# A change to a kernel

A Trainium2 kernel in raw Bass. Each change is traced through the code before it is run; then its result is given, and at the end why.

## The inputs

The reference program's inputs, by name, type and shape:

~~~text
L0_attn_hidden_states: float32 [2, 512, 256]
L0_attn_Wq: float32 [256, 256]
L0_attn_Wk: float32 [256, 256]
L0_attn_Wv: float32 [256, 256]
L0_attn_Wo: float32 [256, 256]
L0_attn_o_norm_w: float32 [16]
L0_ffn_gate_w: float32 [256, 8]
L0_ffn_w_gate: float32 [8, 256, 176]
L0_ffn_w_up: float32 [8, 256, 176]
L0_ffn_w_down: float32 [8, 176, 256]
L0_ffn_sw_gate: float32 [256, 352]
L0_ffn_sw_up: float32 [256, 352]
L0_ffn_sw_down: float32 [352, 256]
L1_attn_Wl: float32 [256, 320]
L1_attn_bl: float32 [320]
L1_attn_Wr: float32 [256, 320]
L1_attn_br: float32 [320]
L1_attn_conv_w: float32 [4, 1, 320]
L1_attn_conv_b: float32 [320]
L1_attn_Wa: float32 [320, 320]
L1_attn_ba: float32 [320]
L1_attn_Wi: float32 [320, 320]
L1_attn_bi: float32 [320]
L1_attn_lam: float32 [320]
L1_attn_Wo: float32 [320, 256]
L1_attn_bo: float32 [256]
L1_ffn_select_weight: float32 [8, 256, 8]
L1_ffn_select_mean_diff: float32 [8, 256]
L1_ffn_imp_center: float32 [8]
L1_ffn_imp_slope: float32 [8]
L1_ffn_lora_update: float32 [8, 256, 8]
L1_ffn_lora_degen: float32 [8, 256, 8]
L1_ffn_bias_w: float32 [8, 256]
L1_ffn_debias_w: float32 [8, 256]
~~~

## The kernel

This version passes the check below. Parts that the changes do not touch are left out, as marked.

~~~python
from contextlib import ExitStack
import numpy as np
import concourse.bass as bass
from concourse import mybir
ALU = mybir.AluOpType
ACT = mybir.ActivationFunctionType
AX = mybir.AxisListType
F32 = mybir.dt.float32
F32R = mybir.dt.float32r
BF16 = mybir.dt.bfloat16
P = 128
B, S, D = 2, 512, 256
T = B * S // P
TB = S // P
KD = D // P
LN_EPS = 1e-5
NEG = -1e30
H, DH, BLK, TOPK = 16, 16, 32, 4
NBLK = S // BLK
GATE_ROW = NBLK + TOPK
HG = 4
NG = H // HG
RMS_EPS = 1e-6
E, EK, EH, SH = 8, 2, 176, 352
ECH = E * EH // P
SCH = -(-SH // P)
CH = ECH + SCH
EROW = E + 8 - EK
HALVES = 2
STEPS = HALVES * CH
SENT, SENT_TEST = 3e38, 1e38
STACK = [(0, 0), (0, 1), (1, 0), (1, 1), (0, 2), (2, 0)]
R_BIAS = len(STACK) * DH
R_MAX = R_BIAS + NBLK
R_ALL = R_MAX + 3
SLOTS = 4
HID = 320
HT = -(-HID // P)
HP = HT * P
TAPS = 4
N_SEL, S_SEL, H_SEL = 8, 8, 8
FW = N_SEL * S_SEL + N_SEL * H_SEL + N_SEL
OW = N_SEL * H_SEL + N_SEL
def unit_loads(g):
    heads = list(range(HG * g, HG * g + HG))
    loads = [(0, heads), (1, heads[:2]), (1, heads[2:])]
    loads += [(i, [h]) for i in (2, 3) for h in heads]
    return loads
LOADS = len(unit_loads(0))
def exp_loads(g):
    heads = list(range(HG * g, HG * g + HG))
    loads = [(j, [h]) for j in (0, 1) for h in heads]
    return loads + [(2, heads[:2]), (2, heads[2:]), (3, heads)]
LAST_LOAD = [max(r for r, (j, _) in enumerate(exp_loads(0)) if j == tile) for tile in range(TB)]
PREP_SLOT = [0, 8]
GATE_SLOT = [6, 14]
SELECT_SLOTS = [[6, 8, 10], [17, 21, 25]]
BIAS_SLOT = [12, 28]
A_SLOT = 16
PASS_SLOTS = B * NG * LOADS // 2
MAX_SLOTS = [A_SLOT + PASS_SLOTS // B, A_SLOT + PASS_SLOTS]
B_SLOT = A_SLOT + PASS_SLOTS
SUM_SLOT = [[B_SLOT + (w * LOADS + r) // 2 + 1 for r in LAST_LOAD] for w in range(B * NG)]
OUT_SLOT = [next(q for q in range(v[-1] + 1, v[-1] + 4) if q % SLOTS >= 2) for v in SUM_SLOT]
SLOT_END = OUT_SLOT[-1] + 1
WO_STEP = 6
DVE_STEP = B_SLOT // SLOTS
YTH_STEP = (B_SLOT + PASS_SLOTS // 2) // SLOTS + 2
def out_unit(q, lag):
    return OUT_SLOT.index(q - lag) if q - lag in OUT_SLOT else None
def spread(ap, axis, n):
    v = ap.unsqueeze(axis)
    shape = list(v.shape)
    shape[axis] = n
    return v.broadcast_to(shape)
class Mem:
    def __init__(self, nc, ctx):
        self.nc, self.ctx = nc, ctx
    def sb(self, name, shape, dt=F32):
        return self.ctx.enter_context(self.nc.sbuf_tensor(name, shape, dt))
    def ps(self, name, dt=F32):
        return self.ctx.enter_context(self.nc.psum_tensor(name, [P, 2048 // (4 if dt == F32 else 2)], dt))
    def sem(self, name):
        return self.ctx.enter_context(self.nc.semaphore(name))
def chain(eng, sem):
    done = [0]
    def link(ins):
        done[0] += 1
        ins.then_inc(sem, 1)
        eng.wait_ge(sem, done[0])
    return link
def split_matmul(pe, out, l_hi, l_lo, r_hi, r_lo, start, stop, skip=False):
    pe.matmul(out, l_hi, r_hi, start=start, stop=False, skip_group_check=skip)
    pe.matmul(out, l_hi, r_lo, start=False, stop=False, skip_group_check=skip)
    return pe.matmul(out, l_lo, r_hi, start=False, stop=stop, skip_group_check=skip)
def layer0(nc, a, x1, cst):
    ctx = ExitStack()
    with ctx:
# ... lines 99 to 109 left out
        QS = m.sb("QS", [P, H, T * P], BF16)
        KS = m.sb("KS", [P, H, T * P], BF16)
        V = m.sb("V", [P, T, H, 32])
# ... lines 113 to 120 left out
        combT = m.sb("combT", [64, T * P], BF16)
        wr = m.sb("wr", [P, 2, 3, 256])
        wh = m.sb("wh", [P, 3, 3, 256], F32R)
        wl = m.sb("wl", [P, 3, 3, 256], F32R)
        gates = m.sb("gates", [P, TB - 1, H, GATE_ROW])
# ... lines 126 to 135 left out
        X = early.sb("X", [P, 4, 512])
# ... lines 137 to 160 left out
        PT = m.sb("PT", [P, 8, 512])
# ... lines 162 to 171 left out
        parts_dram = nc.dram_tensor("parts_dram", (B, 2, 3, D, S), BF16, kind="Internal").ap()
        bias_dram = nc.dram_tensor("bias_dram", (B, D, S), BF16, kind="Internal").ap()
        max_dram = nc.dram_tensor("max_dram", (B, 3 * H, S), BF16, kind="Internal").ap()
# ... lines 175 to 192 left out
        e_in, e_out, comb_ready, combT_ready, combT_read = (
            m.sem(n) for n in ("e_in", "e_out", "comb_ready", "combT_ready", "combT_read"))
        w_in = [m.sem("w_in0"), m.sem("w_in1")]
        wh_ready, wl_ready = m.sem("wh_ready"), m.sem("wl_ready")
        G_ready, U_ready, th_ready, G_read, g_ready, gh_ready, gl_ready, down_done = (
            m.sem(n) for n in ("G_ready", "U_ready", "th_ready", "G_read", "g_ready", "gh_ready", "gl_ready",
                               "down_done"))
        y_read = m.sem("y_read")
        A_ready, A_read, max_ready, maxT_ready, maxT_read, max_out = (
# ... lines 202 to 208 left out
        def tokens(t, n=1):
            return slice(t * P, (t + n) * P)
        def unit_of(u):
            return u // (NG * TB), (u // TB) % NG, u % TB
# ... lines 213 to 230 left out
            def stack_bias(b):
                sp.wait_ge(biasT_read, b + 1)
                sp.dma_start(bias_dram[b].rearrange("(f p) t -> p f t", p=P),
                             biasT[:, :, :]).then_inc(bias_out, 16)
                sp.wait_ge(bias_out, 16 * (b + 1))
                sp.dma_start(QS[R_BIAS:R_MAX, :, b * S:(b + 1) * S],
                             bias_dram[b].rearrange("(h n) t -> n h t", n=NBLK)).then_inc(q_stacked[b], 16)
# ... lines 238 to 255 left out
            def stack_maxima(b):
                sp.wait_ge(maxT_read, b + 1)
                sp.dma_start(max_dram[b], msT[:, b, :]).then_inc(max_out, 16)
                sp.wait_ge(max_out, 16 * (b + 1))
                sp.dma_start(QS[R_MAX:R_ALL, :, b * S:(b + 1) * S],
                             max_dram[b].rearrange("(l h) t -> l h t", l=3)).then_inc(q_stacked[b], 16)
# ... lines 262 to 271 left out
        def _(pool):
# ... lines 273 to 286 left out
            def split_chunk(s):
                pool.wait_ge(wh_ready, s + 1)
                if s >= 3:
                    pool.wait_ge(down_done, s - 2)
                pool.tensor_tensor(wl[:, s % 3, :, :], wr[:, s % 2, :, :], wh[:, s % 3, :, :].bitcast(F32),
                                   ALU.subtract).then_inc(wl_ready, 1)
            def inverse_roots(w):
                pool.wait_ge(rms_in, w + 1)
                pool.tensor_tensor(small[:, 2, :, :], small[:, 1, :, :],
                                   mhalf[:, 0:TB * HG].rearrange("p (i h) -> p i h", h=HG), ALU.pow).then_inc(rms_out, 1)
            def slot(q):
                for b in range(B):
                    if PREP_SLOT[b] < q <= PREP_SLOT[b] + 4:
                        n = 4 * b + q - PREP_SLOT[b] - 1
                        pool.wait_ge(M_ready, n + 1)
                        pool.wait_ge(R1_ready, n + 1)
                        if n >= 4:
                            pool.wait_ge(parts_out[n % 4], 16)
                        pool.tensor_tensor(parts[n % 4][:, 2, :], R1[:, n % 2, :], parts[n % 4][:, 1, :],
                                           ALU.subtract).then_inc(L_ready, 1)
            split_chunk(0)
            for t in range(T):
                pool.wait_ge(qk_read, t + 1)
                pool.tensor_tensor(qkr[:, t, :], rot_a[:, t % 2, :], rot_b[:, t % 2, :],
                                   ALU.add).then_inc(rope_ready, 1)
            for s in range(STEPS):
                if s + 1 < STEPS:
                    split_chunk(s + 1)
                slot(s * SLOTS)
                slot(s * SLOTS + 1)
                pool.wait_ge(gh_ready, s + 1)
                if s >= 2:
                    pool.wait_ge(down_done, s - 1)
                pool.tensor_tensor(gl[:, s % 2, :], gb[:, :], gh[:, s % 2, :].bitcast(F32),
                                   ALU.subtract).then_inc(gl_ready, 1)
# ... lines 322 to 327 left out
                for q in range(s * SLOTS, (s + 1) * SLOTS):
                    if out_unit(q, 3) is not None:
                        inverse_roots(out_unit(q, 3))
            if OUT_SLOT[-1] + 3 >= STEPS * SLOTS:
                inverse_roots(B * NG - 1)
            pool.wait_ge(x_again, 16)
# ... lines 334 to 339 left out
        def _(act):
            def load_chunk(s):
                if s >= 2:
                    act.wait_ge(wh_ready, s - 1)
                    act.wait_ge(wl_ready, s - 1)
                act.dma_start(wr[:, s % 2, :, :], a["w_chunks"][s % CH]).then_inc(w_in[s % 2], 16)
            load_chunk(0)
            load_chunk(1)
# ... lines 348 to 353 left out
            def values(t):
                act.wait_ge(vg_ready, t + 1)
                act.wait_ge(init_done, 1)
                vg = bank[6 + t % 2]
                act.copy(V[:, t, :, 0:DH], vg[:, 0:D].rearrange("p (h d) -> p h d", d=DH))
                act.copy(lg[:, t, :], vg[:, D:D + E]).then_inc(vg_read, 1)
            def split_chunk(s):
                act.wait_ge(w_in[s % 2], 16 * (s // 2 + 1))
                if s >= 3:
                    act.wait_ge(down_done, s - 2)
                act.copy(wh[:, s % 3, :, :], wr[:, s % 2, :, :]).then_inc(wh_ready, 1)
            def bias_rows(b):
                act.wait_ge(biasT_ready, b + 1)
                if b:
                    act.wait_ge(bias_out, 16)
                act.copy(biasT[:, :, :].rearrange("p f t -> p (f t)"), bank_b[2][:, :]).then_inc(biasT_read, 1)
# ... lines 370 to 374 left out
            def half_silu(n):
                act.wait_ge(PV_done, NG * TB)
                act.wait_ge(y_read, 2 * (n + 1))
                act.activation(yth[:, n * TB:(n + 1) * TB, :], y[:, n * TB:(n + 1) * TB, :], ACT.Tanh,
                               scale=0.5).then_inc(yth_ready, 1)
            def slot(q):
                for b in range(B):
                    if PREP_SLOT[b] <= q < PREP_SLOT[b] + 4:
                        k = q - PREP_SLOT[b]
                        n = 4 * b + k
                        act.wait_ge(qkT_ready, n + 1)
                        if b:
                            act.wait_ge(gate_ready, 1)
                            act.wait_ge(kmb_ready, 2)
                            act.wait_ge(R1_ready, 4)
                        act.copy(X[:, k, :], bank[n % 2][:, :]).then_inc(X_ready, 1)
                        if n >= 4:
                            act.wait_ge(parts_out[n % 4], 16)
                        act.wait_ge(X_ready, n + 1)
                        act.copy(parts[n % 4][:, 0, :], X[:, k, :]).then_inc(H_ready, 1)
                    if PREP_SLOT[b] < q <= PREP_SLOT[b] + 4:
                        n = 4 * b + q - PREP_SLOT[b] - 1
                        act.wait_ge(R1_ready, n + 1)
                        act.copy(parts[n % 4][:, 1, :], R1[:, n % 2, :]).then_inc(M_ready, 1)
                    if q == BIAS_SLOT[b]:
                        bias_rows(b)
                    if q == MAX_SLOTS[b] + 1:
                        act.wait_ge(maxT_ready, b + 1)
                        act.copy(msT[:, b, :], bank_b[2][0:48, 0:512]).then_inc(maxT_read, 1)
                if not B_SLOT <= q < B_SLOT + PASS_SLOTS:
                    return
                if q == B_SLOT:
                    act.wait_ge(wol_ready, 1)
                for k in (2 * (q - B_SLOT), 2 * (q - B_SLOT) + 1):
                    j, heads = exp_loads(0)[k % LOADS]
                    n = (S - j * P) * len(heads)
                    act.wait_ge(B_ready, k + 1)
                    if k >= 8:
                        act.wait_ge(PV_done, (k - 8) // LOADS * TB + exp_loads(0)[(k - 8) % LOADS][0] + 1)
                    act.activation(PT[:, k % 8, 0:n], bank[k % 2][:, 0:n], ACT.Exp,
                                   scale=float(DH) ** -0.5).then_inc(P_ready, 1)
            for s in range(STEPS):
                act.wait_ge(G_ready, s + 1)
                if s >= 1:
# ... lines 419 to 423 left out
                slot(s * SLOTS)
                if s < DVE_STEP:
                    split_chunk(s + 1)
                if s + 2 < STEPS:
                    load_chunk(s + 2)
                slot(s * SLOTS + 1)
                if s < DVE_STEP:
                    act.wait_ge(g_ready, s + 1)
                    if s >= 2:
                        act.wait_ge(down_done, s - 1)
                    act.copy(gh[:, s % 2, :], gb[:, :]).then_inc(gh_ready, 1)
                slot(s * SLOTS + 2)
# ... lines 436 to 439 left out
                if s == YTH_STEP:
                    half_silu(0)
            for q in range(STEPS * SLOTS, SLOT_END):
                slot(q)
            half_silu(1)
            for n in range(2 * B):
                act.wait_ge(onT_ready, n + 1)
                act.copy(xh[:, n % 2, (n // 2) * S:(n // 2 + 1) * S], bank[n][:, :]).then_inc(onh_ready, 1)
        @block.vector
        def _(dve):
            link = chain(dve, dve_step)
            for b in range(B):
                dve.wait_ge(x_in[b], 16)
                for t in range(b * TB, (b + 1) * TB):
                    ins = dve.bn_stats(st[:, t, :], x[:, t, :])
                link(ins)
                for t in range(b * TB, (b + 1) * TB):
                    ins = dve.bn_aggr(mv[:, t, :], st[:, t, :])
                link(ins)
                tb = slice(b * TB, (b + 1) * TB)
                dve.tensor_scalar(ve[:, tb], mv[:, tb, 1], LN_EPS, None, ALU.add).then_inc(var_ready, 1)
            for b in range(B):
                dve.wait_ge(rstd_ready, b + 1)
                for t in range(b * TB, (b + 1) * TB):
                    dve.tensor_scalar(xn[:, t, :], x[:, t, :], mv[:, t, 0:1], rstd[:, t:t + 1],
                                      ALU.subtract, ALU.mult).then_inc(xn_ready, 1)
            for n in range(2 * B):
                b, c = n // 2, n % 2
                dve.wait_ge(xh_ready, n + 1)
                dve.tensor_tensor(xl[:, c, b * S:(b + 1) * S], bank[n][:, :],
                                  xh[:, c, b * S:(b + 1) * S].bitcast(F32), ALU.subtract).then_inc(xl_ready, 1)
            dve.wait_ge(sem_const, 16 * 9)
            def rotate(t):
                i = t % TB
                dve.wait_ge(qk_ready, t + 1)
                if t >= 2:
                    dve.wait_ge(rope_ready, t - 1)
                qk = bank[4 + t % 2][:, :].rearrange("p (h s e) -> p h s e", s=2, e=DH // 2)
                rb = rot_b[:, t % 2, :].rearrange("p (h s e) -> p h s e", s=2, e=DH // 2)
                dve.tensor_tensor(rot_a[:, t % 2, :].rearrange("p (h d) -> p h d", d=DH),
                                  bank[4 + t % 2][:, :].rearrange("p (h d) -> p h d", d=DH),
                                  spread(cos[:, i, :], 1, 2 * H), ALU.mult)
                dve.tensor_tensor(rb[:, :, 0, :], qk[:, :, 1, :], spread(sin[:, i, 0:DH // 2], 1, 2 * H), ALU.mult)
                dve.tensor_tensor(rb[:, :, 1, :], qk[:, :, 0, :], spread(sin[:, i, DH // 2:DH], 1, 2 * H),
                                  ALU.mult).then_inc(qk_read, 1)
            def key_means_and_rest(b, k):
                n = 4 * b + k
                dve.wait_ge(X_ready, n + 1)
                dve.wait_ge(H_ready, n + 1)
                if n >= 2:
                    dve.wait_ge(L_ready, n - 1)
                else:
                    dve.wait_ge(rope_ready, T)
                dve.tensor_tensor(R1[:, n % 2, :], X[:, k, :], parts[n % 4][:, 0, :],
                                  ALU.subtract).then_inc(R1_ready, 1)
                if k >= 2:
                    w = 2 * b + k - 2
                    link(dve.tensor_reduce(km[:, w, :], X[:, k, :].rearrange("p (n e) -> p n e", e=BLK),
                                           AX.X, ALU.add))
                    dve.scalar_tensor_tensor(out=kmb[:, w, :, :], in0=spread(km[:, w, :], 1, 8),
                                             scalar=1.0 / BLK, in1=headmask[:, :, :], op0=ALU.mult,
                                             op1=ALU.mult).then_inc(kmb_ready, 1)
            def gates_in(b):
                for i in range(1, TB):
                    dve.wait_ge(gate_ready, b + 1)
                    dve.wait_ge(init_done, 1)
                    if b:
                        dve.wait_ge(bias_ready, TB)
                    o = (i - 1) % 2 * H * NBLK
                    dve.tensor_tensor(gates[:, i - 1, :, 0:NBLK],
                                      bank[(i - 1) // 2][:, o:o + H * NBLK].rearrange("p (h n) -> p h n", n=NBLK),
                                      spread(gate_add[:, i, :], 1, H), ALU.add).then_inc(gate_read, 1)
            def select(t):
                b, i = t // TB, t % TB
                if i == 0:
                    dve.tensor_copy(bias[:, t, :, :], spread(future[:, :], 1, H)).then_inc(bias_ready, 1)
                    return
                dve.wait_ge(gate_read, b * (TB - 1) + i)
                dve.wait_ge(bias_ready, t)
                for h in range(H):
                    ins = dve.max(top[:, h, :], gates[:, i - 1, h, :])
                link(ins)
                for h in range(H):
                    ins = dve.match_replace(picked[:, h, :], top[:, h, :], gates[:, i - 1, h, :], SENT)
                link(ins)
                dve.tensor_scalar(bias[:, t, :, :], picked[:, :, 0:NBLK], SENT_TEST, NEG, ALU.is_lt,
                                  ALU.mult).then_inc(bias_ready, 1)
            def router_in():
                dve.wait_ge(vg_read, T)
                link(dve.tensor_reduce(rm[:, 0, :], lg[:, :, :], AX.X, ALU.max))
                dve.tensor_tensor(rt[:, 0, :, :], lg[:, :, :], spread(rm[:, 0, :], 2, E), ALU.subtract).then_inc(e_in, 1)
            def router_out():
                dve.wait_ge(e_out, 1)
                dve.wait_ge(init_done, 1)
                link(dve.tensor_reduce(rm[:, 1, :], rt[:, 1, :, :], AX.X, ALU.add))
                link(dve.reciprocal(rm[:, 2, :], rm[:, 1, :]))
                link(dve.tensor_tensor(sc[:, :, 0:E], rt[:, 1, :, :], spread(rm[:, 2, :], 2, E), ALU.mult))
                for t in range(T):
                    ins = dve.max(rtop[:, t, :], sc[:, t, :])
                link(ins)
                for t in range(T):
                    ins = dve.match_replace(rpick[:, t, :], rtop[:, t, :], sc[:, t, :], SENT)
                link(ins)
                link(dve.scalar_tensor_tensor(out=rt[:, 2, :, :], in0=rpick[:, :, 0:E], scalar=SENT_TEST,
                                              in1=sc[:, :, 0:E], op0=ALU.is_ge, op1=ALU.mult))
                link(dve.tensor_copy(cs[:, :, 0:E], rt[:, 2, :, :]))
                link(dve.tensor_tensor(rt[:, 3, :, :], rt[:, 2, :, :], cs[:, :, 0:E], ALU.subtract))
                link(dve.tensor_copy(cs[:, :, E:2 * E], rt[:, 3, :, :]))
                dve.tensor_tensor(cs[:, :, 2 * E:3 * E], rt[:, 3, :, :], cs[:, :, E:2 * E],
                                  ALU.subtract).then_inc(comb_ready, 1)
            def head_maxima(k):
                b, g = k // (NG * LOADS), k // LOADS % NG
                i, heads = unit_loads(g)[k % LOADS]
                n = (i + 1) * P
                dve.wait_ge(A_ready, k + 1)
                dve.tensor_reduce(mx[:, b * TB + i, heads[0]:heads[-1] + 1],
                                  bank[k % 2][:, 0:len(heads) * n].rearrange("p (h n) -> p h n", n=n),
                                  AX.X, ALU.max).then_inc(A_read, 1)
            def maxima_parts(b):
                tb = slice(b * TB, (b + 1) * TB)
                dve.wait_ge(A_read, (b + 1) * NG * LOADS)
                link(dve.tensor_scalar(mr[:, 0, :, :], mx[:, tb, :], -1.0, None, ALU.mult))
                link(dve.tensor_copy(ms[:, tb, 0, :], mr[:, 0, :, :]))
                link(dve.tensor_tensor(mr[:, 1, :, :], mr[:, 0, :, :], ms[:, tb, 0, :], ALU.subtract))
                link(dve.tensor_copy(ms[:, tb, 1, :], mr[:, 1, :, :]))
                dve.tensor_tensor(ms[:, tb, 2, :], mr[:, 1, :, :], ms[:, tb, 1, :],
                                  ALU.subtract).then_inc(max_ready, 1)
            def out_rows(w):
                dve.wait_ge(PV_done, (w + 1) * TB)
                if w >= 1:
                    dve.wait_ge(oTT_ready, w)
                dve.tensor_copy(oT[:, :], bank[2][:, :]).then_inc(oT_ready, 1)
            def out_tokens(w):
                b, g = w // NG, w % NG
                dve.wait_ge(oTT_ready, w + 1)
                dve.tensor_copy(ob[:, b * TB:(b + 1) * TB, g * HG:(g + 1) * HG, :],
                                bank[5][:, :].rearrange("p (i h d) -> p i h d", i=TB, d=32)[:, :, :, 0:DH + 1]
                                ).then_inc(ob_ready, 1)
            def heads_of(w):
                b, g = w // NG, w % NG
                return slice(b * TB, (b + 1) * TB), slice(g * HG, (g + 1) * HG)
            def rms_sums(w):
                tb, hs = heads_of(w)
                o, l = ob[:, tb, hs, 0:DH], ob[:, tb, hs, DH]
                dve.wait_ge(ob_ready, w + 1)
                if w:
                    dve.wait_ge(on_ready, w)
                link(dve.tensor_tensor(sq, o, o, ALU.mult))
                link(dve.tensor_reduce(small[:, 0, :, :], sq, AX.X, ALU.add))
                link(dve.tensor_tensor(small[:, 1, :, :], l, l, ALU.mult))
                link(dve.scalar_tensor_tensor(out=small[:, 0, :, :], in0=small[:, 1, :, :], scalar=DH * RMS_EPS,
                                              in1=small[:, 0, :, :], op0=ALU.mult, op1=ALU.add))
                dve.tensor_scalar(small[:, 1, :, :], small[:, 0, :, :], 1.0 / DH, None, ALU.mult).then_inc(rms_in, 1)
            def rms_scale(w):
                tb, hs = heads_of(w)
                dve.wait_ge(rms_out, w + 1)
                link(dve.tensor_tensor(sq, ob[:, tb, hs, 0:DH], spread(small[:, 2, :, :], 3, DH), ALU.mult))
                dve.tensor_tensor(xn[:, tb, hs.start * DH:hs.stop * DH].rearrange("p t (h d) -> p t h d", d=DH), sq,
                                  onorm[:, :].unsqueeze(1).unsqueeze(1).broadcast_to([P, TB, HG, DH]),
                                  ALU.mult).then_inc(on_ready, 1)
            def slot(q):
                for b in range(B):
                    if PREP_SLOT[b] <= q < PREP_SLOT[b] + 4:
                        key_means_and_rest(b, q - PREP_SLOT[b])
                    if q == GATE_SLOT[b]:
                        gates_in(b)
                    for i in range(1, TB):
                        if q == SELECT_SLOTS[b][i - 1]:
                            if i == 1:
                                select(b * TB)
                            select(b * TB + i)
                if A_SLOT <= q < A_SLOT + PASS_SLOTS:
                    for k in (2 * (q - A_SLOT), 2 * (q - A_SLOT) + 1):
                        head_maxima(k)
                for b in range(B):
                    if q + 1 == MAX_SLOTS[b]:
                        maxima_parts(b)
                for w in range(B * NG):
                    if q == SUM_SLOT[w][-1]:
                        out_rows(w)
                if out_unit(q, 0) is not None:
                    out_tokens(out_unit(q, 0))
                if out_unit(q, 2) is not None:
                    rms_sums(out_unit(q, 2))
                if out_unit(q, 4) is not None:
                    rms_scale(out_unit(q, 4))
            def take_y(n):
                dve.wait_ge(down_done, (n + 1) * CH)
                for k in range(2):
                    dve.tensor_copy(y[:, n * TB + 2 * k:n * TB + 2 * k + 2, :],
                                    bank[6 + k][:, :].rearrange("p (t d) -> p t d", d=D)).then_inc(y_read, 1)
            def silu_y(n):
                dve.wait_ge(yth_ready, n + 1)
                half = y[:, n * TB:(n + 1) * TB, :]
                link(dve.scalar_tensor_tensor(out=half, in0=yth[:, n * TB:(n + 1) * TB, :], scalar=1.0, in1=half,
                                              op0=ALU.add, op1=ALU.mult))
            for t in range(T):
                rotate(t)
            router_in()
            router_out()
            for s in range(STEPS):
                c = s % CH
                dve.wait_ge(th_ready, s + 1)
                if s >= 1:
                    dve.wait_ge(g_ready, s)
                dve.scalar_tensor_tensor(out=s2[:, :], in0=th[:, :], scalar=1.0, in1=bank[3][:, :],
                                         op0=ALU.add, op1=ALU.mult).then_inc(G_read, 1)
                slot(s * SLOTS)
                dve.wait_ge(U_ready, s + 1)
                dve.wait_ge(G_read, s + 1)
                if s >= 1:
                    dve.wait_ge(gh_ready, s)
                    dve.wait_ge(gl_ready, s)
                if c < ECH:
                    link(dve.scalar_tensor_tensor(out=uv[:, :], in0=s2[:, :], scalar=0.5, in1=bank[4][:, :],
                                                  op0=ALU.mult, op1=ALU.mult))
                    dve.tensor_tensor(gb[:, :], uv[:, :], bank[5][:, :], ALU.mult).then_inc(g_ready, 1)
                else:
                    dve.scalar_tensor_tensor(out=gb[:, :], in0=s2[:, :], scalar=0.5, in1=bank[4][:, :],
                                             op0=ALU.mult, op1=ALU.mult).then_inc(g_ready, 1)
                if s >= DVE_STEP:
                    dve.wait_ge(g_ready, s + 1)
                    dve.wait_ge(down_done, s - 1)
                    dve.tensor_copy(gh[:, s % 2, :], gb[:, :]).then_inc(gh_ready, 1)
                    if s + 1 < STEPS:
                        dve.wait_ge(w_in[(s + 1) % 2], 16 * ((s + 1) // 2 + 1))
                        dve.tensor_copy(wh[:, (s + 1) % 3, :, :], wr[:, (s + 1) % 2, :, :]).then_inc(wh_ready, 1)
                for q in range(s * SLOTS + 1, (s + 1) * SLOTS):
                    slot(q)
                if s == CH:
                    take_y(0)
                if s == YTH_STEP + 1:
                    silu_y(0)
            take_y(1)
            for q in range(STEPS * SLOTS, SLOT_END):
                slot(q)
            if OUT_SLOT[-1] + 2 >= max(SLOT_END, STEPS * SLOTS):
                rms_sums(B * NG - 1)
            if OUT_SLOT[-1] + 4 >= max(SLOT_END, STEPS * SLOTS):
                rms_scale(B * NG - 1)
            for n in range(2 * B):
                dve.wait_ge(onh_ready, n + 1)
                part = (slice(None), n % 2, slice((n // 2) * S, (n // 2 + 1) * S))
                dve.tensor_tensor(xl[part], bank[n][:, :], xh[part].bitcast(F32), ALU.subtract).then_inc(onl_ready, 1)
            silu_y(1)
            for n in range(T // 2):
                pair = slice(2 * n, 2 * n + 2)
                dve.wait_ge(s_ready, n + 1)
                dve.scalar_tensor_tensor(out=y[:, pair, :], in0=y[:, pair, :], scalar=0.5,
                                         in1=bank[4 + n % 2][:, :].rearrange("p (t d) -> p t d", d=D),
                                         op0=ALU.mult, op1=ALU.mult).then_inc(gated_ready, 1)
        @block.tensor
        def _(pe):
            pe.wait_ge(cst["ident_in"], 16)
            for n in range(2 * B):
                b, c = n // 2, n % 2
                for i in range(TB):
                    pe.wait_ge(xn_ready, b * TB + i + 1)
                    ins = pe.transpose(bank[n][:, i * P:(i + 1) * P], xn[:, b * TB + i, c * P:(c + 1) * P], ident[:, :])
                ins.then_inc(xT_ready, 1)
            pe.wait_ge(wph_ready, 1)
            pe.wait_ge(wpl_ready, 1)
            def project(t):
                pe.wait_ge(xl_ready, 2 * (t // TB + 1))
                if t >= 2:
                    pe.wait_ge(qk_read, t - 1)
                    pe.wait_ge(vg_read, t - 1)
                for c in range(KD):
                    ins = split_matmul(pe, bank[4 + t % 2][:, :], xh[:, c, tokens(t)], xl[:, c, tokens(t)],
                                       wp_h[:, c, 0:512], wp_l[:, c, 0:512], c == 0, c == KD - 1)
                ins.then_inc(qk_ready, 1)
                for c in range(KD):
                    ins = split_matmul(pe, bank[6 + t % 2][:, 0:264], xh[:, c, tokens(t)], xl[:, c, tokens(t)],
                                       wp_h[:, c, 512:776], wp_l[:, c, 512:776], c == 0, c == KD - 1)
                ins.then_inc(vg_ready, 1)
            def transpose_qk(b, k):
                n = 4 * b + k
                if k == 0:
                    pe.wait_ge(rope_ready, (b + 1) * TB)
                if b and k < 2:
                    pe.wait_ge(gate_read, TB - 1)
                if n >= 2:
                    pe.wait_ge(X_ready, n - 1)
                for i in range(TB):
                    ins = pe.transpose(bank[n % 2][:, i * P:(i + 1) * P], qkr[:, b * TB + i, k * P:(k + 1) * P],
                                       ident[:, :])
                ins.then_inc(qkT_ready, 1)
            def block_gates(b):
                pe.wait_ge(kmb_ready, 2 * (b + 1))
                pe.wait_ge(X_ready, 4 * (b + 1))
                for i in range(1, TB):
                    for f in range(2):
                        o = (i - 1) % 2 * H * NBLK + f * P
                        ins = pe.matmul(bank[(i - 1) // 2][:, o:o + P], X[:, f, i * P:(i + 1) * P],
                                        kmb[:, 2 * b + f, :, :], start=True, stop=True)
                ins.then_inc(gate_ready, 1)
            def transpose_bias(b):
                pe.wait_ge(bias_ready, (b + 1) * TB)
                if b:
                    pe.wait_ge(biasT_read, 1)
                for f in range(2):
                    for i in range(TB):
                        ins = pe.transpose(bank_b[2][:, f * 512 + i * P:f * 512 + (i + 1) * P],
                                           bias[:, b * TB + i, f * 8:(f + 1) * 8, :], ident_b[:, :])
                ins.then_inc(biasT_ready, 1)
            def transpose_comb():
                pe.wait_ge(sem_const, 16 * 9)
                pe.wait_ge(comb_ready, 1)
                for t in range(T):
                    ins = pe.transpose(bank_b[6][0:64, t * P:(t + 1) * P], cs[:, t, :], ident_b[:, :])
                ins.then_inc(combT_ready, 1)
                pe.wait_ge(combT_read, 1)
            for t in range(T):
                project(t)
            pe.wait_ge(xl_ready, 2 * B)
            pe.wait_ge(qk_read, T)
            pe.wait_ge(vg_read, T)
            def scores_by_query(k):
                b, g, r = k // (NG * LOADS), k // LOADS % NG, k % LOADS
                if g == 0 and r == 0:
                    pe.wait_ge(q_stacked[b], 16 * (len(STACK) + 1))
                    pe.wait_ge(k_stacked[b], 16 * len(STACK))
                    pe.wait_ge(kconst_ready, 16)
                i, heads = unit_loads(g)[r]
                n = (i + 1) * P
                if k < 2:
                    pe.wait_ge(gate_read, B * (TB - 1))
                else:
                    pe.wait_ge(A_read, k - 1)
                for o, h in enumerate(heads):
                    out = bank[k % 2][:, o * n:(o + 1) * n]
                    pe.matmul(out, QS[0:R_MAX, h, b * S + i * P:b * S + (i + 1) * P],
                              KS[0:R_MAX, h, b * S:b * S + n], start=True, stop=False)
                    ins = pe.matmul(out[:, n - P:n], ident_b[:, :], tri[:, 0, :], start=False, stop=True)
                ins.then_inc(A_ready, 1)
            def scores_by_key(k):
                w, r = k // LOADS, k % LOADS
                b = w // NG
                j, heads = exp_loads(w % NG)[r]
                n = S - j * P
                if w % NG == 0 and r == 0:
                    pe.wait_ge(q_stacked[b], 16 * (len(STACK) + 2))
                if k == 0:
                    pe.wait_ge(A_read, B * NG * LOADS)
                if k >= 2:
                    pe.wait_ge(P_ready, k - 1)
                for o, h in enumerate(heads):
                    out = bank[k % 2][:, o * n:(o + 1) * n]
                    pe.matmul(out, KS[0:R_ALL, h, b * S + j * P:b * S + (j + 1) * P],
                              QS[0:R_ALL, h, b * S + j * P:(b + 1) * S], start=True, stop=False)
                    ins = pe.matmul(out[:, 0:P], ident_b[:, :], tri[:, 1, :], start=False, stop=True)
                ins.then_inc(B_ready, 1)
            def transpose_maxima(b):
                pe.wait_ge(max_ready, b + 1)
                pe.wait_ge(biasT_read, 2)
                for i in range(TB):
                    ins = pe.transpose(bank_b[2][0:48, i * P:(i + 1) * P],
                                       ms[:, b * TB + i, :, :].rearrange("p l h -> p (l h)"), ident_b[:, :])
                ins.then_inc(maxT_ready, 1)
            def values_sum(u):
                b, g, j = unit_of(u)
                q = u // TB
                pe.wait_ge(P_ready, q * LOADS + LAST_LOAD[j] + 1)
                if j == 0 and q >= 1:
                    pe.wait_ge(oT_ready, q)
                if u == 0:
                    pe.wait_ge(maxT_read, B)
                n = S - j * P
                loads = [(r, o, h) for r, (tile, heads) in enumerate(exp_loads(g)) if tile == j
                         for o, h in enumerate(heads)]
                for c, (r, o, h) in enumerate(loads):
                    ins = pe.matmul(bank[2][32 * c:32 * (c + 1), j * P:S], V[:, b * TB + j, h, :],
                                    PT[:, (q * LOADS + r) % 8, o * n:(o + 1) * n], start=(j == 0), stop=(j == TB - 1))
                ins.then_inc(PV_done, 1)
            def transpose_out(q):
                pe.wait_ge(oT_ready, q + 1)
                pe.wait_ge(g_ready, min(OUT_SLOT[q] // SLOTS + 1, STEPS))
                for i in range(TB):
                    ins = pe.transpose(bank[5][:, i * P:(i + 1) * P], oT[:, i * P:(i + 1) * P], ident[:, :])
                ins.then_inc(oTT_ready, 1)
            def gate_product(s):
                part = slice(s // CH * S, (s // CH + 1) * S)
                w = s % 3
                pe.wait_ge(wl_ready, s + 1)
                if s >= 1:
                    pe.wait_ge(G_read, s)
                for k in range(KD):
                    ins = split_matmul(pe, bank[3][:, :], wh[:, w, k, 0:P], wl[:, w, k, 0:P],
                                       xh[:, k, part], xl[:, k, part], k == 0, k == KD - 1)
                ins.then_inc(G_ready, 1)
            def up_product(s):
                n, c = s // CH, s % CH
                part = slice(n * S, (n + 1) * S)
                w = s % 3
                if s >= 1:
                    pe.wait_ge(g_ready, s)
                for k in range(KD):
                    ins = split_matmul(pe, bank[4][:, :], wh[:, w, k, P:2 * P], wl[:, w, k, P:2 * P],
                                       xh[:, k, part], xl[:, k, part], k == 0, k == KD - 1)
                if c < ECH:
                    if any(q < s * SLOTS for q in OUT_SLOT):
                        pe.wait_ge(ob_ready, sum(q < s * SLOTS for q in OUT_SLOT))
                    ins = pe.matmul(bank[5][:, :], ksel[:, c, :], combT[:, part], start=True, stop=True)
                ins.then_inc(U_ready, 1)
            def down(s, k):
                c, w = s % CH, s % 3
                pe.wait_ge(gl_ready, s + 1)
                if c == 0 and s:
                    pe.wait_ge(y_read, 2)
                for o in range(2):
                    ins = split_matmul(pe, bank[6 + k][:, o * D:(o + 1) * D],
                                       gh[:, s % 2, tokens(2 * k + o)], gl[:, s % 2, tokens(2 * k + o)],
                                       wh[:, w, 2, :], wl[:, w, 2, :], c == 0 and o == 0, c == CH - 1, skip=True)
                if k:
                    ins.then_inc(down_done, 1)
            def slot(q):
                for b in range(B):
                    if PREP_SLOT[b] <= q < PREP_SLOT[b] + 4:
                        transpose_qk(b, q - PREP_SLOT[b])
                    if q == GATE_SLOT[b]:
                        block_gates(b)
                    if q == BIAS_SLOT[b]:
                        transpose_bias(b)
                if A_SLOT <= q < A_SLOT + PASS_SLOTS:
                    for k in (2 * (q - A_SLOT), 2 * (q - A_SLOT) + 1):
                        scores_by_query(k)
                for b in range(B):
                    if q == MAX_SLOTS[b] + 1:
                        transpose_maxima(b)
                if B_SLOT <= q < B_SLOT + PASS_SLOTS:
                    for k in (2 * (q - B_SLOT), 2 * (q - B_SLOT) + 1):
                        scores_by_key(k)
                for w in range(B * NG):
                    for j in range(TB):
                        if q == SUM_SLOT[w][j]:
                            values_sum(w * TB + j)
                if out_unit(q, 0) is not None:
                    transpose_out(out_unit(q, 0))
            for s in range(STEPS):
                gate_product(s)
                slot(s * SLOTS)
# ... lines 881 to 889 left out
                slot(s * SLOTS + 3)
            down(STEPS - 1, 0)
            down(STEPS - 1, 1)
            for q in range(STEPS * SLOTS, SLOT_END):
                slot(q)
            for n in range(2 * B):
# ... lines 896 to 912 left out
def layer1(nc, a, x1, out, cst):
    ctx = ExitStack()
    with ctx:
# ... lines 916 to 957 left out
        Y = m.sb("Y", [P, T, FW])
# ... lines 959 to 964 left out
        ZO = m.sb("ZO", [P, T, OW])
        ZT = m.sb("ZT", [OW, T * P])
# ... lines 967 to 971 left out
        def sem(name):
            if name not in sems:
                sems[name] = m.sem("l1_" + name)
            return sems[name]
        w_in = {n: m.sem("in_" + n) for n in ("lr", "ai", "o", "f", "vec", "selc")}
        var_ready, rstd_ready, xn_ready, nsq_ready = (sem(n) for n in ("var", "rstd", "xn", "nsq"))
        xT_ready, xh_ready, xl_ready = sem("xT"), sem("xh"), sem("xl")
        wh_ready, wl_ready = sem("wh"), sem("wl")
        R_ready, rin_ready, u_ready, uh_ready, ul_ready = (
            sem(n) for n in ("R", "rin", "u", "uh", "ul"))
# ... lines 982 to 994 left out
        def tokens(t):
            return slice(t * P, (t + 1) * P)
        block = ctx.enter_context(nc.Block())
        @block.sync
        def _(sp):
            def load(dst, src, s):
                sp.dma_start(dst, src).then_inc(w_in[s], 16)
            load(w_lr, a["w_lr"].rearrange("(k p) n -> p k n", p=P), "lr")
            load(w_f[:, :, :], a["w_f"].rearrange("(k p) n -> p k n", p=P), "f")
# ... lines 1004 to 1020 left out
        def _(pool):
# ... lines 1022 to 1028 left out
            for k, (lo, raw, hi) in enumerate(((w_lr_l, w_lr, w_lr_h), (w_ai_l, w_ai, w_ai_h), (w_o_l, w_o, w_o_h))):
                pool.wait_ge(wh_ready, k + 1)
                pool.tensor_tensor(lo[:, :, :], raw, hi[:, :, :].bitcast(F32), ALU.subtract).then_inc(wl_ready, 1)
            def rests_of_u(b):
                for p in range(HT):
                    n = b * HT + p
                    pool.wait_ge(uh_ready, n + 1)
                    pool.tensor_tensor(ul[:, b, p, :], u[:, b, p, :], uh[:, b, p, :].bitcast(F32),
                                       ALU.subtract).then_inc(ul_ready, 1)
            def rests_of_products(b):
                for p in range(HT):
                    pool.wait_ge(ph_ready, b * HT + p + 1)
                    if b:
                        pool.wait_ge(O_ready, 1)
                    pool.tensor_tensor(pl[:, p, :], drv[:, p, :], ph[:, p, :].bitcast(F32),
                                       ALU.subtract).then_inc(pl_ready, 1)
# ... lines 1045 to 1052 left out
        def _(act):
            link = chain(act, act_step)
            act.wait_ge(w_in["lr"], 16)
            act.copy(w_lr_h[:, :, :], w_lr).then_inc(wh_ready, 1)
            for n in range(2 * B):
                b, c = n // 2, n % 2
# ... lines 1059 to 1061 left out
            def convolution_in(b):
                for p in range(HT):
                    n = b * HT + p
                    act.wait_ge(R_ready, n + 1)
                    if n >= 2:
                        act.wait_ge(u_ready, n - 1)
                    act.activation(rin[:, n % 2, TAPS - 1:], bank[4 + p][:, :], ACT.Identity,
                                   bias=vec[:, 1, p:p + 1]).then_inc(rin_ready, 1)
                    act.wait_ge(rin_ready, n + 1)
                    act.activation(cv[:, n % 2, :], rin[:, n % 2, 0:S], ACT.Identity, scale=vec[:, 6, p:p + 1],
                                   bias=vec[:, 2, p:p + 1]).then_inc(tap_ready, 1)
            def split_u(b):
                for p in range(HT):
                    act.wait_ge(u_ready, b * HT + p + 1)
                    act.copy(uh[:, b, p, :], u[:, b, p, :]).then_inc(uh_ready, 1)
            def left_gelu(b):
                for p in range(HT):
                    act.wait_ge(L_ready, b * HT + p + 1)
                    act.activation(left[:, b, p, :], bank[p][:, :], ACT.Gelu_apprx_tanh,
                                   bias=vec[:, 0, p:p + 1]).then_inc(left_ready, 1)
            def decays(b):
                act.wait_ge(vec_ready, 1)
                act.wait_ge(wl_ready, 3)
                if b:
                    act.wait_ge(prod_ready, HT)
# ... lines 1087 to 1103 left out
            def split_products(b):
                for p in range(HT):
                    act.wait_ge(prod_ready, b * HT + p + 1)
                    if b:
                        act.wait_ge(O_ready, 1)
                    act.copy(ph[:, p, :], drv[:, p, :]).then_inc(ph_ready, 1)
            def transposed_selection():
                for n in range(2):
                    act.wait_ge(ZT_ready, n + 1)
                    act.copy(ZT[:, n * 512:(n + 1) * 512], bank[6 + n][0:OW, :]).then_inc(ZT_read, 1)
            act.wait_ge(w_in["vec"], 16)
            convolution_in(0)
            act.wait_ge(w_in["ai"], 16)
            act.copy(w_ai_h[:, :, :], w_ai).then_inc(wh_ready, 1)
            split_u(0)
            act.wait_ge(vec_dve, 1)
            act.activation(vec2[:, 1, :], vec2[:, 0, :], ACT.Exp, scale=-1.0).then_inc(vec_exp, 1)
            for t in range(T):
# ... lines 1122 to 1124 left out
                act.activation(xsq[:, :], xn[:, t, :], ACT.Square, accum_out=nsq[:, t:t + 1]).then_inc(nsq_ready, 1)
            act.wait_ge(w_in["o"], 16)
            act.copy(w_o_h[:, :, :], w_o).then_inc(wh_ready, 1)
            left_gelu(0)
            convolution_in(1)
# ... lines 1130 to 1144 left out
        def _(dve):
# ... lines 1146 to 1165 left out
            for n in range(2 * B):
                b, c = n // 2, n % 2
                dve.tensor_copy(xT[:, c, b * S:(b + 1) * S], bank[n][:, :]).then_inc(xT_copied, 1)
            dve.wait_ge(w_in["vec"], 16)
            link(dve.tensor_scalar(vec2[:, 8, :], vec[:, 5, :], -1.0, None, ALU.mult))
            dve.tensor_tensor(vec2[:, 0, :], vec[:, 5, :], vec2[:, 8, :], ALU.max).then_inc(vec_dve, 1)
# ... lines 1172 to 1188 left out
            def conv(b, p):
                n = b * HT + p
                dve.wait_ge(tap_ready, n + 1)
                r, c = rin[:, n % 2, :], cv[:, n % 2, :]
                for k in (1, 2):
                    link(dve.scalar_tensor_tensor(out=c, in0=r[:, k:S + k], scalar=vec[:, 6 + k, p:p + 1],
                                                  in1=c, op0=ALU.mult, op1=ALU.add))
                dve.scalar_tensor_tensor(out=u[:, b, p, :], in0=r[:, 3:S + 3], scalar=vec[:, 9, p:p + 1],
                                         in1=c, op0=ALU.mult, op1=ALU.add).then_inc(u_ready, 1)
            def edit_in():
# ... lines 1199 to 1208 left out
                NS = N_SEL * S_SEL
# ... lines 1210 to 1217 left out
                link(dve.tensor_tensor(z[:, 0, :, :], z[:, 0, :, :], z[:, 2, :, :], ALU.mult))
                dve.wait_ge(w_in["selc"], 16 * 5)
                link(dve.tensor_tensor(z[:, 0, :, :], z[:, 0, :, :], spread(sel_vec[:, 0, :], 1, T), ALU.subtract))
                link(dve.tensor_tensor(z[:, 1, :, :], z[:, 0, :, :], spread(sel_vec[:, 1, :], 1, T), ALU.mult))
                dve.tensor_scalar(z[:, 1, :, :], z[:, 1, :, :], -88.0, None, ALU.max).then_inc(z_ready, 1)
            def edit_select():
                NS = N_SEL * S_SEL
# ... lines 1225 to 1257 left out
            def gated_out(b):
                for k in range(2):
                    dve.wait_ge(O_ready, b + 1)
                    dve.tensor_tensor(o1[b][:, 2 * k:2 * k + 2, :], bank[6 + k][:, :].rearrange("p (t d) -> p t d", d=D),
                                      spread(bo[:, :], 1, 2), ALU.add).then_inc(o_read, 1)
                for t in range(b * TB, (b + 1) * TB):
                    dve.wait_ge(o_read, 2 * b + (t % TB) // 2 + 1)
                    dve.wait_ge(edited, t + 1)
                    dve.scalar_tensor_tensor(out=xn[:, t, :], in0=o1[b][:, t % TB, :], scalar=0.5, in1=ed[:, t, :],
                                             op0=ALU.mult, op1=ALU.mult).then_inc(gated_ready, 1)
# ... lines 1268 to 1272 left out
            decay_constants()
            dve.wait_ge(w_in["selc"], 16 * 5)
            edit_select()
            recurrence(0)
# ... lines 1277 to 1293 left out
        def _(pe):
# ... lines 1295 to 1300 left out
            def branch_in(b, side, first_bank, done):
                for p in range(HT):
                    w = slice(side * HP + p * P, side * HP + (p + 1) * P)
                    if b and side:
                        pe.wait_ge(rin_ready, p + 1)
                    if b and not side:
                        pe.wait_ge(left_ready, p + 1)
                    for k in range(KD):
                        ins = split_matmul(pe, bank[first_bank + p][:, :], w_lr_h[:, k, w], w_lr_l[:, k, w],
                                           xh[:, k, b * S:(b + 1) * S], xl[:, k, b * S:(b + 1) * S],
                                           k == 0, k == KD - 1)
                    ins.then_inc(done, 1)
            def gates(b):
                pe.wait_ge(wl_ready, 2)
                if b == 0:
                    pe.wait_ge(left_ready, B * HT)
# ... lines 1317 to 1328 left out
            def mix_out(b):
                pe.wait_ge(wl_ready, 3)
                pe.wait_ge(D_read, T)
                if b:
                    pe.wait_ge(o_read, 2)
                for k in range(HT):
                    pe.wait_ge(pl_ready, b * HT + k + 1)
                    for i in range(TB):
                        ins = split_matmul(pe, bank[6 + i // 2][:, i % 2 * D:(i % 2 + 1) * D],
                                           ph[:, k, tokens(i)], pl[:, k, tokens(i)], w_o_h[:, k, :], w_o_l[:, k, :],
                                           k == 0 and i % 2 == 0, k == HT - 1, skip=True)
                ins.then_inc(O_ready, 1)
            def edit_products():
                pe.wait_ge(w_in["f"], 64)
                for k in range(KD):
                    ins = pe.matmul(bank[7][0:2 * N_SEL, 0:FW], md[:, k, :], w_f[:, k, :],
# ... lines 1345 to 1356 left out
            def edit_update():
                pe.wait_ge(ZO_ready, 1)
                for t in range(T):
                    ins = pe.transpose(bank[6 + t // TB][0:OW, t % TB * P:(t % TB + 1) * P], ZO[:, t, :], ident[:, :])
                    if t % TB == TB - 1:
                        ins.then_inc(ZT_ready, 1)
                pe.wait_ge(w_in["selc"], 16 * 5)
                pe.wait_ge(ZT_read, 2)
                for n in range(TB):
# ... lines 1366 to 1370 left out
                    ins.then_inc(D_ready, 1)
            pe.wait_ge(wl_ready, 1)
            pe.wait_ge(xl_ready, 2)
            branch_in(0, 1, 4, R_ready)
# ... lines 1375 to 1384 left out
_OUTS = [((2, 512, 256), 'float32')]
def _constants():
# ... lines 1387 to 1392 left out
    def by_tile(v):
        return np.ascontiguousarray(v.reshape(TB, P, -1).transpose(1, 0, 2))
# ... lines 1395 to 1410 left out
    return {
# ... lines 1412 to 1423 left out
        "c_rank": np.tile(np.arange(N_SEL, 0, -1, dtype=f), (P, 1)),
    }
def _layout(v):
    def pad(w, rows, cols):
        return np.pad(w, ((0, rows - w.shape[0]), (0, cols - w.shape[1])))
    def wide(w):
        return w.transpose(1, 0, 2).reshape(D, E * EH)
# ... lines 1431 to 1439 left out
    def side(w):
        return w.transpose(1, 0, 2).reshape(D, -1)
# ... lines 1442 to 1460 left out
def program(nc, a, out):
    with ExitStack() as ctx:
        m = Mem(nc, ctx)
        x1 = m.sb("x1", [P, T, D])
        cst = {"ident": m.sb("ident", [P, P]), "ident_b": m.sb("ident_b", [P, P], BF16),
               "ident_in": m.sem("ident_in")}
        layer0(nc, a, x1, cst)
        layer1(nc, a, x1, out, cst)
def kernel(**inputs):
# ... lines 1470 to 1477 left out
    for name, v in data.items():
        v = _np.ascontiguousarray(v)
        arrays[f"in_{name}_dram"] = v
        args[name] = nc.dram_tensor(f"in_{name}_dram", v.shape, _mybir.dt.from_np(v.dtype), kind="ExternalInput").ap()
    (shape, dtype), = _OUTS
    out = nc.dram_tensor("out_0_dram", shape, _mybir.dt.from_np(_np.dtype(dtype)), kind="ExternalOutput").ap()
# ... lines 1484 to 1487 left out
~~~

## The check

Each version is built for the chip and then run in the instruction-level simulator with its race detector on. The run must end, and the outputs must be finite and agree with the reference within bounds. A version can fail by a data race, a semaphore race, a deadlock, NaN or inf, wrong values, a read of memory that it has not written, or a refusal by the build. The simulator fills memory that was never written with NaN and refuses most reads of bytes that still belong to an earlier tile.

## Change 1, to the kernel above

~~~diff
--- before.py
+++ after.py
@@ -639,6 +639,11 @@
             router_out()
             for s in range(STEPS):
                 c = s % CH
+                if s >= DVE_STEP and s + 1 < STEPS:
+                    dve.wait_ge(w_in[(s + 1) % 2], 16 * ((s + 1) // 2 + 1))
+                    dve.wait_ge(wl_ready, s + 1)
+                    dve.wait_ge(down_done, s - 1)
+                    dve.tensor_copy(wh[:, (s + 1) % 3, :, :], wr[:, (s + 1) % 2, :, :]).then_inc(wh_ready, 1)
                 dve.wait_ge(th_ready, s + 1)
                 if s >= 1:
                     dve.wait_ge(g_ready, s)
@@ -661,9 +666,6 @@
                     dve.wait_ge(g_ready, s + 1)
                     dve.wait_ge(down_done, s - 1)
                     dve.tensor_copy(gh[:, s % 2, :], gb[:, :]).then_inc(gh_ready, 1)
-                    if s + 1 < STEPS:
-                        dve.wait_ge(w_in[(s + 1) % 2], 16 * ((s + 1) // 2 + 1))
-                        dve.tensor_copy(wh[:, (s + 1) % 3, :, :], wr[:, (s + 1) % 2, :, :]).then_inc(wh_ready, 1)
                 for q in range(s * SLOTS + 1, (s + 1) * SLOTS):
                     slot(q)
                 if s == CH:
~~~

### Trace

1. The diff, hunk by hunk.
   - Hunk 1, top of the DVE step loop for s >= DVE_STEP and s + 1 < STEPS: adds waits on `w_in[(s + 1) % 2]`, `wl_ready` >= s+1 and `down_done` >= s-1, then the copy `wr` slot (s+1)%2 -> `wh` slot (s+1)%3 with `wh_ready` +1.
   - Hunk 2: removes the same copy and its `w_in` wait from after the `gh` copy. The `gh` copy keeps its `g_ready` and `down_done` waits.
   - No shape, bank or allocation changes.

2. Constants. ECH = 8*176/128 = 11, SCH = 3, CH = 14, STEPS = 28. LOADS = 11, PASS_SLOTS = 44, B_SLOT = 16+44 = 60, DVE_STEP = 15. DVE therefore copies chunks 16 (s=15) to 27 (s=26). ACT's `split_chunk(s + 1)` under `s < DVE_STEP` makes chunks 1 to 15. Each chunk is still made once, and `wh_ready` ends at 28.

3. Does DVE's `wh_ready` increment race with ACT's at the handover? At s=15 DVE waits `wl_ready` >= 16. Pool posts the 16th after `pool.wait_ge(wh_ready, s + 1)` with s=15, so ACT's 16 increments have landed. DVE then makes it 17. The added `wl_ready` wait closes this. Later increments all come from DVE, each behind the previous one's Pool split.

4. Who still reads `wh` slot (s+1)%3? It held chunk s-2.
   - PE: gate, up and down of s-2. `down_done` rises once per chunk, on the last matmul of k=1. The Trainium skill states that matmuls start and complete in program order, so the value s-1 covers all of chunk s-2. At s=15, slot 1 held chunk 13 and the wait is 14. At s=20, slot 0 held chunk 18 and the wait is 19. At s=26, slot 0 held chunk 24 and the wait is 25.
   - Pool reads `wh` of chunk s-2 for `wl`; that is done at `wl_ready` s-1, below the awaited s+1.

5. Is `wr` slot (s+1)%2 full, and can it be overwritten? Chunk 16 is the ninth load on `w_in[0]`: 16*(16//2+1) = 144. Chunk 27 is the fourteenth on `w_in[1]`: 16*14 = 224. The next load on that semaphore is chunk s+3, held by `act.wait_ge(wh_ready, s - 1)` with argument s+3, hence s+2, which this very copy supplies, and by the matching `wl_ready` wait. Two DMAs never share the semaphore in flight, so the full count means landed data.

6. Can the earlier position deadlock through `wl_ready`? DVE at the top of s needs Pool's `split_chunk(s)`, issued at the top of Pool's iteration s-1. It needs `wh_ready` s+1, from the top of DVE step s-1 (ACT step 14 for s=15), and `down_done` s-2. Pool's iteration s-2 must end first: it needs `gh_ready` s-1, from DVE step s-2, and `inverse_roots` for OUT_SLOT+3 = q, whose `rms_sums` runs in slot q-1. All of that lies in finished DVE steps. Pool lines 322 to 327 are left out.

7. Can it deadlock through `down_done` s-1? Down of chunk s-2 precedes down of s-1; PE loop lines 881 to 889 are left out, but the tail `down(STEPS - 1, 0)` after the loop shows a lag of one step, so it belongs to PE step s-1. What does PE need by then?
   - `gate_product(s-1)` needs `wl_ready` s, from an earlier DVE copy.
   - `up_product(s-1)` needs `g_ready` s-1, and down of s-2 needs `gl_ready` s-1; both come from DVE step s-2.
   - `transpose_out` needs `g_ready` of its own step, issued before DVE reaches the top of s, and `oT_ready` from an earlier slot.
   - For s=15, `take_y(0)` already waited for 14. For s=16, down of chunk 14 needs `y_read` 2, given by that `take_y`.

   No requirement points at DVE step s or later.

8. Can it deadlock through `w_in`? Chunk s+1 is loaded in ACT step s-1, after `G_ready` s and slot 4(s-1), waiting `wh_ready` s and `wl_ready` s. At s=16, ACT step 15 first does slot 60 (k=0,1: `B_ready` 1 and 2), which PE supplies after `A_read` 88, DVE's slot 59. Exp at k=8 is in slot 64 and needs `PV_done` 1 from slot 62. `half_silu(0)` at step 22 needs `PV_done` 16, reached at slot 60+43//2+1 = 82, PE step 20. ACT lines 419 to 423 and 436 to 439 are left out. No printed ACT wait depends on the DVE step that is waiting.

9. What did the removed block leave behind? Its neighbour `gh` still waits `g_ready` s+1. `gb` is rewritten only after `gh_ready` and `gl_ready`. `s2` is rewritten after `g_ready` s. The new copy touches neither `s2`, `th` nor `gb`, so it adds no same-engine hazard on them. The operand pair, F32 SBUF to F32R SBUF, is the old one on the same engine.

10. Weighing. The riskiest new access is the earlier write of `wh[:, (s + 1) % 3]`; `dve.wait_ge(down_done, s - 1)` closes it against PE, and `dve.wait_ge(wl_ready, s + 1)` orders both Pool's read and the handover of `wh_ready`. No cycle appears in the printed waits, and the values are unchanged. The forecast is a pass, with slight doubt from the omitted loop lines.

Verdict before the run: it passes the check (chance of passing: 93 in 100).

### Result

The version passed the check.

## Why change 1 passed

A near version failed with a semaphore race:

~~~text
SemaphoreRace: DVE (I-1801) increments semaphore 153:wh_ready from 16 to 17 and is not ordered after Pool (I-297)'s wait for it >= 16, which can be met by Activation (I-696) (incremented it to 16) and also by this update: on hardware the wait may pass after either.
~~~

From that version to this one:

~~~diff
--- before.py
+++ after.py
@@ -642,4 +642,5 @@
                 if s >= DVE_STEP and s + 1 < STEPS:
                     dve.wait_ge(w_in[(s + 1) % 2], 16 * ((s + 1) // 2 + 1))
+                    dve.wait_ge(wl_ready, s + 1)
                     dve.wait_ge(down_done, s - 1)
                     dve.tensor_copy(wh[:, (s + 1) % 3, :, :], wr[:, (s + 1) % 2, :, :]).then_inc(wh_ready, 1)
~~~

The copy `wr` -> `wh` moves from just after the `gh` copy, in the middle of the DVE step body, to its top. At s = 15 it raises `wh_ready` to 17, while ACT made the first 16 increments. Pool's `pool.wait_ge(wh_ready, s + 1)` for chunk 15 asks for 16.

In the old place DVE had already passed `dve.wait_ge(U_ready, s + 1)`. PE gives that only after `pe.wait_ge(wl_ready, s + 1)` in `gate_product`, so Pool's wait had already passed. At the top of the step no printed wait before the copy, other than the added one, supplies that order.

The added `dve.wait_ge(wl_ready, s + 1)` restores it. Pool's 16th `wl_ready` increment follows its wait for `wh_ready` >= 16. The near version differs only by this line. Its message names the pair exactly: DVE (I-1801) raises 16 to 17, unordered after Pool (I-297)'s wait for >= 16, which Activation (I-696) can meet. The rule, taken from the message, is that an increment must be ordered after an earlier wait that it could also meet, or after the increments that this wait counted; here it was ordered after neither.

The slot itself is guarded by `dve.wait_ge(down_done, s - 1)`: at s = 15 it asks for 14, so `down` of chunk 13, the former holder of `wh` slot 1, is done. `w_in` at 144 shows that chunk 16 has landed. The simulator pass settles nothing about a chip; that is not run.

The trace in hindsight. The forecast was right, and step 3 decided it: it ties the new `wl_ready` wait to Pool's wait for 16 and the change of producer.

Step 6 says `gh_ready` s-1 comes "from DVE step s-2". For s = 15 and 16 it is 14 and 15, from ACT steps 13 and 14; DVE supplies it only from s = 17.

Step 7 says `wl_ready` s comes "from an earlier DVE copy". Pool raises it, and for s = 15 and 16 the chunks behind it, 14 and 15, were copied by ACT. It also says of `g_ready` and `gl_ready` "both come from DVE step s-2"; Pool raises `gl_ready`.

None of these changes the finding. Steps 6 to 8 rested partly on left-out Pool, PE and ACT lines; the pass settles that doubt about a deadlock in the simulator.

To carry over. When a copy that increments a shared semaphore moves ahead of waits in its step, check at the trip where the producing engine changes that, for every earlier wait on that semaphore which the new increment could meet, the wait or the increments it counted are still ordered before the new increment, by a direct wait or through another engine.
